# A change to a kernel

A Trainium2 kernel in raw Bass. Each change is traced through the code before it is run; then its result is given, and at the end why.

## The inputs

The reference program's inputs, by name, type and shape:

~~~text
L0_attn_x: float32 [8, 512, 256]
L0_attn_W_qkv: float32 [256, 768]
L0_attn_b_qkv: float32 [768]
L0_attn_W_proj: float32 [256, 256]
L0_attn_b_proj: float32 [256]
L0_ffn_gate_w: float32 [7, 256]
L0_ffn_expert_bias: float32 [7]
L0_ffn_sw1: float32 [256, 256]
L0_ffn_sb1: float32 [256]
L0_ffn_sw2: float32 [256, 256]
L0_ffn_sb2: float32 [256]
L0_ffn_rw1: float32 [7, 256, 256]
L0_ffn_rb1: float32 [7, 256]
L0_ffn_rw2: float32 [7, 256, 256]
L0_ffn_rb2: float32 [7, 256]
~~~

## The kernel

This version passes the check below. Parts that the changes do not touch are left out, as marked.

~~~python
# ... lines 1 to 3 stand in the diff
from concourse import mybir
F32 = mybir.dt.float32
F32R = mybir.dt.float32r
U32 = mybir.dt.uint32
I32 = mybir.dt.int32
ALU = mybir.AluOpType
ACT = mybir.ActivationFunctionType
AX = mybir.AxisListType
P = 128
B, T, C = 8, 512, 256
HEADS = 16
DH = C // HEADS
TT = T // P
NT = B * TT
CH = C // P
HH = HEADS // CH
DIST = [0] + [1 << k for k in range(T.bit_length() - 1)]
ND = len(DIST)
E = 7
SHARED = E
EPS = 1e-5
SCALE = DH ** -0.5
ROW = C + 2
BLIND = 2
TILES_B = 12
RT = (B - BLIND) * TILES_B
SLOTS = RT * P
# ... lines 31 to 44 stand in the diff
def constants():
    c = np.zeros((P, NCONST), np.float32)
    p = np.arange(P)
    def put(name, v):
# ... lines 49 to 55 stand in the diff
    put("ones", np.ones((1, P)))
    put("edges", np.arange(NT)[None] * P)
    put("tile_no", np.arange(RT)[None])
    put("lane", p[:, None])
    put("rank0", (E - 1 - np.arange(E))[None])
    put("expert", np.arange(E)[None])
    put("token2", 2 * (np.arange(NT)[None] * P + p[:, None]))
    put("row_expert", np.where(p < 2 * E, p % E, -1)[:, None])
# ... lines 64 to 70 stand in the diff
            s[d, :, ch // DH, d, ch] = 1.0
    return c, s.reshape(P, 8 * P)
def batch_plan(routed):
    steps = []
    for i in range(TILES_B + 3 if routed else 0):
        steps += [("down", i - 3)] if 0 <= i - 3 < TILES_B else []
# ... lines 77 to 99 stand in the diff
    for _ in range(2 if _s[0] == "turn" else 1 if _s[0] in ("qkv", "shared_up", "shared_down", "pv", "project") else 0):
        USE.setdefault(_s, []).append(sum(map(len, USE.values())))
USES = sum(map(len, USE.values()))
BANKS = 3
assert USES % BANKS == 0
BANK_USES = USES // BANKS
def build(nc, x, w_qkv, b_qkv, w_proj, bias_rows, gate_t, expert_bias, w1, w2, sb1, consts, spread,
# ... lines 107 to 112 left out
    with ExitStack() as ctx:
        def sb(name, shape, dt=F32):
            return ctx.enter_context(nc.sbuf_tensor(name, shape, dt))
        def bank(name):
            return ctx.enter_context(nc.psum_tensor(name, [P, 512], F32))
        def sem(name):
            return ctx.enter_context(nc.semaphore(name))
        rows = sb("rows", [P, NT, ROW])
        xnt = sb("xnt", [P, B, CH * T])
# ... lines 122 to 125 left out
        sp_r = sb("sp_r", [P, 8, P], F32R)
# ... lines 127 to 129 left out
        gate = sb("gate", [P, CH, E])
# ... lines 131 to 134 left out
        qkv = sb("qkv", [P, 6, T])
        prod = sb("prod", [P, RING, T])
        part = sb("part", [P, 2, T])
        acc = sb("acc", [P, CH, T])
# ... lines 139 to 147 left out
        ys = sb("ys", [P, 2, C])
        pick = sb("pick", [16, 4, P], F32R)
        home = sb("home", [P, 4], U32)
        homef = sb("homef", [P, 2])
        lg = part[:].rearrange("p a b -> p (a b)")[:, 0:NT * E].rearrange("p (t e) -> p t e", e=E)
        weight = sb("weight", [P, 2, NT])
        where = sb("where", [P, 2, NT], U32)
        where_pad = sb("where_pad", [P, E + TAIL], U32)
# ... lines 156 to 182 stand in the diff
        logit_done, lg_done = sem("logit_done"), sem("lg_done")
        brow_done, brow_in = sem("brow_done"), sem("brow_in")
        rank_done, count_done, gap_done, exp_done = map(sem, ("rank_done", "count_done", "gap_done", "exp_done"))
        route_done, pad_done = sem("route_done"), sem("pad_done")
        scattered = sem("scattered")
        d_full = [sem(f"d_full{i}") for i in range(BANKS)]
# ... lines 189 to 195 stand in the diff
        hs_h, hs_l = sem("hs_h"), sem("hs_l")
        sh_stored = sem("sh_stored")
        xs_in = [sem("xs_in0"), sem("xs_in1")]
        tx_done, xs_hi, xs_lo = sem("tx_done"), sem("xs_hi"), sem("xs_lo")
        up_done, gelu_done = sem("up_done"), sem("gelu_done")
        th_done, hr_hi, hr_lo = sem("th_done"), sem("hr_hi"), sem("hr_lo")
        down_done, y_made = sem("down_done"), sem("y_made")
        y_out = [sem("y_out0"), sem("y_out1")]
        home_f, home_done, pick_done = sem("home_f"), sem("home_done"), sem("pick_done")
        dve_done = sem("dve_done")
        act_turn, pool_turn, dve_turn, sp_turn = map(sem, ("act_turn", "pool_turn", "dve_turn", "sp_turn"))
        c_in = [sem("c_in0"), sem("c_in1")]
        g_parts, silu_done, sg_done, o_made = sem("g_parts"), sem("silu_done"), sem("sg_done"), sem("o_made")
        c_out = [sem("c_out0"), sem("c_out1")]
        def chunk_list():
# ... lines 211 to 225 stand in the diff
        def hold(eng, turn, s, v):
            eng.wait_ge(s, v)
            if turn is not None and not isinstance(v, int):
                eng.sem_inc(turn, 1)
        def drained(eng, turn, b, use):
            hold(eng, turn, d_free[use % BANKS], b * BANK_USES + use // BANKS + 2)
        def use_of(kind, i, j=0):
# ... lines 233 to 240 left out
        def _(sp):
            for b in range(2):
                sp.dma_start(rows[:, b * TT:(b + 1) * TT, 0:C], x_b[b]).then_inc(x_in[b], 16)
            sp.dma_start(cst[:], consts).then_inc(small_in, 16)
            sp.dma_start(bqkv[:], b_qkv).then_inc(small_in, 16)
            sp.dma_start(bs1[:], sb1).then_inc(small_in, 16)
            sp.dma_start(gate[:], gate_t.rearrange("(c p) e -> p c e", p=P)).then_inc(small_in, 16)
            sp.dma_start(ebias[:], expert_bias.rearrange("(a e) -> a e", a=1).to_broadcast([P, E])).then_inc(small_in, 16)
            sp.dma_start(sco[0:16].rearrange("p a b c -> p (a b c)")[:, 0:256], bias_rows[:, 0:C]).then_inc(brow_in, 16)
            sp.dma_start(prb[0:16].rearrange("p a b c -> p (a b c)")[:, 0:256], bias_rows[:, C:2 * C]).then_inc(brow_in, 16)
# ... lines 251 to 258 stand in the diff
                    drained(sp, sp_turn, b, use_of("shared_down", i))
                sp.dma_start(shared_b[bass.ds(b, 1)].rearrange("a p t c -> p (a t) c"), sh_out).then_inc(sh_stored, 16)
            sp.wait_ge(scattered, 16 * (2 * NT + E + TAIL - 4))
            for n in range(2):
                sp.wait_ge(y_out[n], 32)
            with sp.Fori(BLIND, B) as b:
                for kind, i in batch_plan(True):
# ... lines 266 to 271 left out
                    if kind == "shared_down" and i == 1:
                        for j in range(2):
                            drained(sp, sp_turn, b, use_of("shared_down", j))
                        sp.dma_start(shared_b[bass.ds(b, 1)].rearrange("a p t c -> p (a t) c"), sh_out)\
                            .then_inc(sh_stored, 16)
            sp.wait_ge(sh_stored, 16 * (B + 1))
            for n in range(2):
                sp.wait_ge(y_out[n], 16 * (RT // 2 + 2))
            with sp.Fori(0, B // 2) as g:
                for n in range(2):
                    hold(sp, sp_turn, c_out[n], g * 16 + 16)
                    cx, csh, cy = comb(n)
                    b = g * 2 + n
                    sp.dma_start(cx, x_b[bass.ds(b, 1)].rearrange("a p t c -> p (a t) c")).then_inc(c_in[n], 16)
                    sp.dma_start(csh, shared_b[bass.ds(b, 1)].rearrange("a p t c -> p (a t) c")).then_inc(c_in[n], 16)
                    sp.dma_start(cy, routed_b[bass.ds(b, 1)].rearrange("a p t c -> p (a t) c")).then_inc(c_in[n], 16)
            for n in range(2):
                sp.wait_ge(c_out[n], 16 * (B // 2 + 1))
# ... lines 290 to 337 stand in the diff
                                           ALU.subtract).then_inc(p_l, 1)
                    if kind == "pv" and i % ND:
                        h, d = i // ND, i % ND
                        n = h * (ND - 1) + d - 1
                        lo = DIST[d]
                        if d == 1:
                            drained(pool, None, b, use_of("pv", i - 1))
                        pool.wait_ge(part_added, b * 18 + n + 2)
                        drained(pool, None, b, use_of("pv", i))
                        pool.tensor_tensor(acc[:, h, lo:T], acc[:, h, lo:T], part[:, n % 2, lo:T],
                                           ALU.add).then_inc(part_added, 1)
                    if kind == "tx":
                        m = m0 + i
                        pool.wait_ge(down_done, m + 1)
                        pool.sem_inc(pool_turn, 1)
                        pool.tensor_copy(pick[:, i % 4, :], tile_row[:, bass.ds(m, 1)].to_broadcast([16, P]))\
                            .then_inc(pick_done, 1)
                    if kind == "down":
                        m = m0 + i
                        pool.wait_ge(home_done, m + 3)
                        pool.wait_ge(y_made, m + 2)
                        pool.sem_inc(pool_turn, 1)
                        pool.indirect_dma_start(
# ... lines 361 to 370 stand in the diff
                    cx, csh, cy = comb(n)
                    pool.wait_ge(silu_done, b + 1)
                    pool.tensor_tensor(cy[:, :, 0:C], csh, xnt[:, bass.ds(b, 1), :].rearrange("p a (t c) -> p (a t) c", c=C),
                                       ALU.mult).then_inc(sg_done, 1)
        @block.scalar
        def _(act):
# ... lines 377 to 383 stand in the diff
                src, hi, lo = chunks[n]
                act.wait_ge(raw_in[n % RING], 16 * (n // RING + 1))
# ... lines 386 to 398 stand in the diff
            act.activation(weight[:, 1, :], rk[7][:, 0:NT], ACT.Exp).then_inc(exp_done, 1)
            def batch(b, routed):
                def full(use):
                    wait(d_full[use % BANKS], b * BANK_USES + use // BANKS + 1)
                    return bank_d[use % BANKS], d_free[use % BANKS]
                m0 = (b - BLIND) * TILES_B
                for kind, i in batch_plan(routed):
                    if kind == "split":
                        act.activation(t_h[:].rearrange("p c n -> p (c n)"),
                                       xnt[:, bass.ds(b, 1), :].rearrange("p a n -> p (a n)"), ACT.Copy).then_inc(split_h, 1)
                    if kind == "qkv":
                        half, which = divmod(i, 3)
                        src, free = full(USE[kind, i][0])
                        act.activation(qkv[:, i, :], src[:], ACT.Identity,
                                       bias=bqkv[:, which * CH + half:which * CH + half + 1]).then_inc(free, 1)
                    if kind == "shared_up":
                        src, free = full(USE[kind, i][0])
                        wait(sh_stored, b * 16 + 16)
                        act.activation(hs[:, i, :], src[:], ACT.Gelu, bias=bs1[:, i:i + 1]).then_inc(free, 1)
                        if i == 1:
                            for j in range(2):
                                drained(act, act_turn, b, use_of(kind, j))
                            act.activation(t_h[:], hs[:], ACT.Copy).then_inc(hs_h, 1)
                    if kind == "shared_down":
                        src, free = full(USE[kind, i][0])
# ... lines 424 to 429 stand in the diff
                    if kind == "turn":
                        wait(normed, b * 2 + i + 1)
                        act.activation(phl[:, :, :, 0, :], prb[:], ACT.Copy).then_inc(p_h, 1)
                        for j, use in enumerate(USE[kind, i]):
                            src, free = full(use)
                            act.activation(turned[:, i, j, :], src[:], ACT.Copy).then_inc(free, 1)
                    if kind == "mix_split":
                        wait(part_added, b * 18 + 20)
                        act.activation(t_h[:], acc[:], ACT.Copy).then_inc(mix_h, 1)
                    if kind == "project":
                        src, free = full(USE[kind, i][0])
                        act.activation(xnt[:, bass.ds(b, 1), i * T:(i + 1) * T].rearrange("p a n -> p (a n)"),
                                       src[:], ACT.Copy).then_inc(free, 1)
                    m = m0 + i
                    if kind == "tx":
                        wait(tx_done, m + 3)
                        wait(up_done, m + 1)
                        act.activation(xs_h[:].rearrange("p c n -> p (c n)"), bank_tx[:, 0:C], ACT.Copy).then_inc(xs_hi, 1)
                    if kind == "up":
                        wait(up_done, m + 2)
                        wait(th_done, m + 1)
                        act.activation(hr[:], bank_up[:, 0:C], ACT.Gelu).then_inc(gelu_done, 1)
# ... lines 452 to 455 left out
                    if kind == "down":
                        wait(down_done, m + 5)
                        wait(y_out[i % 2], 16 * ((b - BLIND) * (TILES_B // 2) + i // 2 + 2))
                        act.activation(ys[:, i % 2, :], bank_down[:, 0:C], ACT.Copy).then_inc(y_made, 1)
# ... lines 460 to 463 left out
            act.sem_inc(c_out[0], 16)
            act.sem_inc(c_out[1], 16)
            with act.Fori(0, B // 2) as g:
                for n in range(2):
                    b = g * 2 + n
                    cx, csh, cy = comb(n)
                    wait(g_parts, b * 8 + 8)
                    act.activation(csh, cy[:, :, C:2 * C], ACT.Silu).then_inc(silu_done, 1)
                    wait(o_made, b + 1)
                    act.dma_start(out_b[bass.ds(b, 1)].rearrange("a p t c -> p (a t) c"), cx).then_inc(c_out[n], 16)
        @block.vector
        def _(dve):
            count = [0]
            def step(ins, base=None):
                count[0] += 1
# ... lines 479 to 485 stand in the diff
                r = raw[0:16].rearrange("p a b c -> p (a b c)")[:, 0:C]
                dst = brow[:, j * C:(j + 1) * C]
                tmp = part[0:16, 0, j * C:(j + 1) * C]
                step(dve.tensor_copy(dst, r))
                step(dve.tensor_tensor(tmp, r, dst.bitcast(F32), ALU.subtract))
                step(dve.tensor_scalar(tmp, tmp, k("row_lo")[0:16], None, ALU.mult))
                step(dve.scalar_tensor_tensor(dst, dst.bitcast(F32), k("row_hi")[0:16], tmp, ALU.mult, ALU.add))
            step(dve.tensor_scalar(part[0:16, 1, 0:P], k("ones")[0:16], k("row_expert")[0:16], None, ALU.mult))
            step(dve.tensor_scalar(dense_pick[:], part[0:16, 1, 0:P], -1.0, None, ALU.is_equal))
# ... lines 495 to 523 stand in the diff
                return a.rearrange("p (a e) -> p a e", a=1).to_broadcast([P, NT, E])
            rank, win, sel1, sel2, slot, tmp, total = map(te, rk[0:7])
            small = rk[7]
            step(dve.tensor_copy(rank, row_e(k("rank0"))))
            for s in range(1, E):
                step(dve.tensor_tensor(win[:, :, 0:E - s], lg[:, :, 0:E - s], lg[:, :, s:E], ALU.is_ge))
# ... lines 530 to 533 left out
            dve.tensor_tensor(win, sel1, sel2, ALU.add).then_inc(rank_done, 1)
# ... lines 535 to 538 left out
            dve.tensor_tensor(small[:, 0:NT], weight[:, 1, :], weight[:, 0, :], ALU.subtract).then_inc(gap_done, 1)
# ... lines 540 to 545 left out
                step(dve.tensor_tensor_scan(tmp[:, :, e], k("ones")[:, 0:NT], total[:, :, e], 0.0, ALU.mult, ALU.add))
# ... lines 547 to 559 left out
            step(dve.tensor_tensor_scan(end, k("ones")[:, 0:E], tiles, 0.0, ALU.mult, ALU.add))
# ... lines 561 to 577 left out
            step(dve.tensor_tensor(over, pad[:, 0:E], end, ALU.is_ge))
            step(dve.scalar_tensor_tensor(pad[:, 0:E], over, FAR, pad[:, 0:E], ALU.mult, ALU.add))
            step(dve.tensor_scalar(pad[:, E:], k("tail"), end[:, E - 1:E], None, ALU.add))
            step(dve.tensor_copy(where_pad[:], pad))
            dve.wait_ge(exp_done, 1)
            step(dve.tensor_scalar(small[:, 0:NT], weight[:, 1, :], 1.0, None, ALU.add))
# ... lines 584 to 590 stand in the diff
                origin = b * per + start if not isinstance(b, int) else None
                def mark(ins):
                    step(ins, origin)
                def full(use):
                    dve.wait_ge(d_full[use % BANKS], b * BANK_USES + use // BANKS + 1)
                    return bank_d[use % BANKS], d_free[use % BANKS]
                m0 = (b - BLIND) * TILES_B
                for kind, i in batch_plan(routed):
# ... lines 599 to 605 left out
                    if kind in ("product", "product_rest"):
                        for j in range(2):
                            drained(dve, None, b, use_of("qkv", 3 * i + j))
                        for d in range(ND)[:RING] if kind == "product" else range(ND)[RING:]:
                            lo = DIST[d]
                            n = i * ND + d
                            dve.wait_ge(prod_used, b * 2 * ND + n + 1)
# ... lines 613 to 619 stand in the diff
                        dve.wait_ge(s_free, b * 2 + i + 2)
                        mark(dve.tensor_reduce(red[:, 0], sco[:].rearrange("p t d h -> p t h d"), AX.X, ALU.max))
                        dve.tensor_tensor(sco[:], sco[:],
                                          red[:, 0:1].rearrange("p a t h -> p t a h").to_broadcast([P, TT, ND, HH]),
                                          ALU.subtract).then_inc(shifted, 1)
                    if kind == "soft_norm":
# ... lines 626 to 628 left out
                        dve.tensor_tensor(prb[:], prb[:],
                                          red[:, 2:3].rearrange("p a t h -> p t a h").to_broadcast([P, TT, ND, HH]),
                                          ALU.mult).then_inc(normed, 1)
                    if kind == "shared_up" and i == 1:
                        dve.wait_ge(hs_h, b + 1)
                        dve.tensor_tensor(t_l[:], hs[:], t_h[:].bitcast(F32), ALU.subtract).then_inc(hs_l, 1)
                    if kind == "pv":
                        h, d = i // ND, i % ND
                        lo = DIST[d]
                        src, free = full(USE[kind, i][0])
                        if d == 0:
                            dve.wait_ge(sh_stored, b * 16 + 32)
                            dve.wait_ge(mix_l, b + 1)
                            drained(dve, None, b, use_of("qkv", 3 * h + 2))
                            dve.tensor_tensor(acc[:, h, :], src[:], qkv[:, 3 * h + 2, :], ALU.mult).then_inc(free, 1)
                        else:
                            n = h * (ND - 1) + d - 1
                            dve.wait_ge(part_added, b * 18 + n + 1)
                            at = lo % 2
# ... lines 648 to 674 left out
            dve.sem_inc(mix_l, 1)
# ... lines 676 to 680 left out
            with dve.Fori(0, B // 2) as g:
                for n in range(2):
# ... lines 683 to 685 left out
                    for j in range(2):
                        for t in range(TT):
# ... lines 688 to 690 left out
                            ins = dve.scalar_tensor_tensor(half, half, w, other, ALU.mult, ALU.add)
                            ins.then_inc(g_parts, 1)
                        dve.wait_ge(g_parts, b * 8 + j * 4 + 4)
                    dve.wait_ge(sg_done, b + 1)
                    dve.tensor_tensor(cx, cx, cy[:, :, 0:C], ALU.add).then_inc(o_made, 1)
        @block.tensor
# ... lines 697 to 729 stand in the diff
                    for a, w in ((0, 0), (0, 1), (1, 0)):
                        mm = pe.matmul(dst, left[a](c), right[w](c), start=first and n == 0,
                                       stop=last and n == 3 * CH - 1)
                        n += 1
                return mm
            def batch(b, routed):
# ... lines 736 to 741 left out
                for kind, i in batch_plan(routed):
# ... lines 743 to 756 left out
                    if kind in ("shared_down", "project"):
# ... lines 758 to 765 left out
                        for j in range(2):
                            s = slice((2 * i + j) * P, (2 * i + j + 1) * P)
                            o = dst[:, j * C:(j + 1) * C]
                            three(o, [lambda c: t_h[:, c, s], lambda c: t_l[:, c, s]], [wh, wl], last=False)
                            mm = pe.matmul(o, dense_pick[:], bias, start=False, stop=True)
                        mm.then_inc(fullsem, 1)
                    if kind == "scores":
                        pe.wait_ge(s_free, b * 2 + i + 1)
# ... lines 774 to 784 stand in the diff
                        for j, use in enumerate(USE[kind, i]):
                            dst, fullsem = take(use)
                            n0 = (0, SECOND * 2 * HH)[j]
                            for t in range(TT):
                                mm = pe.transpose(dst[:, t * P:(t + 1) * P], flat[:, t, n0:n0 + P], ident)
                            mm.then_inc(fullsem, 1)
                    if kind == "pv":
                        h, d = i // ND, i % ND
                        if d == 0:
                            for j in range(2):
                                drained(pe, None, b, use_of("turn", h, j))
                        dst, fullsem = take(USE[kind, i][0])
                        lo = DIST[d] // 2 * 2
# ... lines 798 to 800 left out
                    if kind == "tx":
                        pe.wait_ge(xs_in[i % 2], 16 * ((b - BLIND) * (TILES_B // 2) + i // 2 + 1))
                        pe.wait_ge(xs_lo, m + 1)
                        for c in range(CH):
                            mm = pe.transpose(bank_tx[:, c * P:(c + 1) * P], xs[:, i % 2, c * P:(c + 1) * P], ident)
                        mm.then_inc(tx_done, 1)
                    if kind == "th":
                        pe.wait_ge(gelu_done, m + 2)
                        pe.wait_ge(hr_lo, m + 1)
                        for c in range(CH):
                            mm = pe.transpose(bank_th[:, c * P:(c + 1) * P], hr[:, c * P:(c + 1) * P], ident)
# ... lines 812 to 834 left out
def kernel(L0_attn_x, L0_attn_W_qkv, L0_attn_b_qkv, L0_attn_W_proj, L0_attn_b_proj, L0_ffn_gate_w,
# ... lines 836 to 841 left out
    a["b_qkv"] = np.asarray(L0_attn_b_qkv).reshape(-1, P).T
    a["sb1"] = np.asarray(L0_ffn_sb1).reshape(-1, P).T
    a["gate_t"] = np.asarray(L0_ffn_gate_w).T
    a["w1"] = np.concatenate([np.asarray(L0_ffn_rw1), np.asarray(L0_ffn_sw1)[None]])
    a["w2"] = np.concatenate([np.asarray(L0_ffn_rw2), np.asarray(L0_ffn_sw2)[None]])
    routed = np.concatenate([np.asarray(L0_ffn_rb1), np.asarray(L0_ffn_rb2)], axis=1)
# ... lines 848 to 854 stand in the diff
        args[name] = nc.dram_tensor(f"in_{name}", v.shape, F32, kind="ExternalInput").ap()
    args["out"] = nc.dram_tensor("out_x", (B, T, C), F32, kind="ExternalOutput").ap()
    args["slots_dram"] = nc.dram_tensor("slots", (SLOTS, ROW), F32, kind="Internal").ap()
    args["routed_dram"] = nc.dram_tensor("routed", (2 * B * T, C), F32, kind="Internal").ap()
    args["shared_dram"] = nc.dram_tensor("shared", (B * T, C), F32, kind="Internal").ap()
    build(nc, **args)
    r = run_bass_kernel_spmd(nc, [arrays], core_ids=[0])
    return r.results[0]["out_x"]
~~~

## The check

Each version is built for the chip and then run in the instruction-level simulator with its race detector on. The run must end, and the outputs must be finite and agree with the reference within bounds. A version can fail by a data race, a semaphore race, a deadlock, NaN or inf, wrong values, a read of memory that it has not written, or a refusal by the build. The simulator fills memory that was never written with NaN and refuses most reads of bytes that still belong to an earlier tile.

## Change 1, to the kernel above

~~~diff
--- before.py
+++ after.py
@@ -1,3 +1,4 @@
+import itertools
 from contextlib import ExitStack
 import numpy as np
 import concourse.bass as bass
@@ -31,14 +32,15 @@
 TAIL = SLOTS // P - 2 * NT
 FAR = 1.0e6
 SECOND = ND - 8
+SENDS_FIRST = 22
 RING = 4
 assert RT >= 2 * NT + E - 1 and 128 * 8 == P * 8
 CONST = {}
 _at = 0
-for _name, _n in (("ident", P), ("head_sum", HH), ("mask", TT * ND), ("before", P), ("ones", P),
+for _name, _n in (("ident", P), ("head_sum", 2 * (ND - 1) * HH + HH), ("mask", TT * ND), ("before", P), ("ones", P),
                   ("edges", NT), ("tile_no", RT), ("lane", 1), ("rank0", E), ("expert", E),
                   ("token2", NT), ("row_expert", 1), ("row_hi", 1), ("row_lo", 1), ("tail", TAIL),
-                  ("minus_half", TT)):
+                  ("minus_half", NT)):
     CONST[_name] = (_at, _n)
     _at += _n
 NCONST = _at
@@ -49,7 +51,7 @@
         at, n = CONST[name]
         c[:, at:at + n] = np.broadcast_to(np.asarray(v, np.float32), (P, n))
     put("ident", np.eye(P))
-    put("head_sum", (p[:, None] // DH == np.arange(HH)[None, :]))
+    put("head_sum", (p[:, None] // DH == np.arange(2 * (ND - 1) * HH + HH)[None, :] - (ND - 1) * HH))
     tok = np.arange(TT)[None, :, None] * P + p[:, None, None]
     put("mask", np.where(tok >= np.array(DIST)[None, None, :], 0.0, -1e30).reshape(P, -1))
     put("before", p[:, None] < p[None, :])
@@ -64,7 +66,7 @@
     put("row_hi", ((p < E) | (p == 2 * E))[:, None])
     put("row_lo", (((p >= E) & (p < 2 * E)) | (p == 2 * E + 1))[:, None])
     put("tail", np.arange(TAIL)[None] * P + p[:, None])
-    put("minus_half", np.full((1, TT), -0.5))
+    put("minus_half", np.full((1, NT), -0.5))
     s = np.zeros((8, 2, HH, 8, P), np.float32)
     for d in range(8):
         for ch in range(P):
@@ -77,23 +79,21 @@
         steps += [("th", i - 2)] if 0 <= i - 2 < TILES_B else []
         steps += [("up", i - 1)] if 0 <= i - 1 < TILES_B else []
         steps += [("tx", i)] if i < TILES_B else []
-    plan = [("split", 0)] + [("qkv", i) for i in range(3)] + [("product", 0), ("product_rest", 0)]
+    def fill(n):
+        taken = steps[:n]
+        del steps[:n]
+        return taken
+    plan = [("split", 0)] + fill(3)
+    plan += [("qkv", i) for i in range(2)] + [("product", 0)] + [("qkv", 2), ("product_rest", 0)]
     plan += [("qkv", i) for i in range(3, 6)]
-    plan += [("shared_up", 0), ("shared_up", 1)]
-    plan += [("scores", 0), ("product", 1), ("soft_max", 0)]
-    plan += steps[:9]
-    plan += [("shared_down", 0), ("shared_down", 1)]
-    plan += [("product_rest", 1), ("scores", 1), ("soft_norm", 0), ("turn", 0), ("soft_max", 1)]
-    steps = steps[9:]
-    rest = max(0, len(steps) - 2 * ND)
-    for h in range(CH):
-        for i in range(ND):
-            plan += [("pv", h * ND + i)]
-            if h == 0 and i == 0:
-                plan += [("soft_norm", 1), ("turn", 1)]
-            plan += steps[:1]
-            steps = steps[1:]
-    plan += [("mix_split", 0)] + steps + [("project", 0), ("project", 1)]
+    plan += [("scores", 0), ("score_turn", 0), ("shared_up", 0), ("product", 1), ("soft_max", 0), ("shared_up", 1)]
+    plan += fill(4)
+    plan += [("product_rest", 1), ("scores", 1), ("score_turn", 1), ("soft_norm", 0)]
+    plan += [("shared_down", 0), ("shared_down", 1), ("turn", 0), ("soft_max", 1)]
+    plan += fill(3) + [("soft_norm", 1), ("turn", 1)]
+    for n in range(CH * ND):
+        plan += [("pv", n)] + fill(2 if n % 2 else 1)
+    plan += [("mix_split", 0)] + fill(len(steps)) + [("project", 0), ("project", 1)]
     return plan
 USE = {}
 for _s in [s for s in batch_plan(False)]:
@@ -156,27 +156,32 @@
         tile_ef = sb("tile_ef", [P, RT])
         tile_ei = sb("tile_ei", [1, RT], I32)
         tile_row = sb("tile_row", [16, RT])
-        stats = sb("stats", [P, TT, 6])
-        mv = sb("mv", [P, TT, 2])
-        rstd = sb("rstd", [P, 2, TT])
+        ysf = ys[:].rearrange("p a b -> p (a b)")
+        mv = ysf[:, 0:2 * NT].rearrange("p (t a) -> p t a", a=2)
+        rstd = ysf[:, 2 * NT:4 * NT].rearrange("p (a t) -> p a t", a=2)
+        stats = ysf[:, 4 * NT:4 * NT + 6 * TT].rearrange("p (t a) -> p t a", a=6)
         def k(name):
             at, n = CONST[name]
             return cst[:, at:at + n]
         ident = k("ident")
         qf = qkv[:].rearrange("p a b -> p (a b)")
         rk = [qf[:, 1024 + i * 256:1024 + (i + 1) * 256] for i in range(8)]
-        xt_f = qkv[:, 0:CH, :]
-        xr = acc[:].rearrange("p c (t n) -> p (c t) n", n=C)
-        sh_out = xr
+        xt_f = [qkv[:, 0:CH, :], qkv[:, CH:2 * CH, :]]
+        sh_rows = acc[:].rearrange("p c (t n) -> p (c t) n", n=C)
+        xr = [sh_rows, qkv[:, 4:6, :].rearrange("p c (t n) -> p (c t) n", n=C)]
+        score_t = part
+        sh_out = sh_rows
         hs = acc
         zpad = xs[:, 0, :]
         bank_d = [bank(f"bank_d{i}") for i in range(BANKS)]
         bank_s, bank_tx, bank_up, bank_th, bank_down = map(
             bank, ("bank_s", "bank_tx", "bank_up", "bank_th", "bank_down"))
+        xt_bank = [bank_d[0:2], [bank_d[2], bank_th]]
+        logit_bank = [bank_s, bank_up]
         x_in = [sem(f"x_in{i}") for i in range(B)]
         small_in = sem("small_in")
         raw_in = [sem(f"raw_in{i}") for i in range(RING)]
-        hi_made, lo_made = sem("hi_made"), sem("lo_made")
+        hi_made, lo_early, lo_late = sem("hi_made"), sem("lo_early"), sem("lo_late")
         mv_done, rstd_done, pool_ve = sem("mv_done"), sem("rstd_done"), sem("pool_ve")
         xr_done, rows_done = sem("xr_done"), sem("rows_done")
         t_done, xt_done = sem("t_done"), sem("xt_done")
@@ -189,7 +194,7 @@
         d_free = [sem(f"d_free{i}") for i in range(BANKS)]
         split_h, split_l = sem("split_h"), sem("split_l")
         prod_ready, prod_used = sem("prod_ready"), sem("prod_used")
-        s_free = sem("s_free")
+        s_free, sums_out, s_full = map(sem, ("s_free", "sums_out", "s_full"))
         shifted, exped, normed, p_h, p_l = map(sem, ("shifted", "exped", "normed", "p_h", "p_l"))
         part_added = sem("part_added")
         mix_h, mix_l = sem("mix_h"), sem("mix_l")
@@ -211,15 +216,15 @@
             wq = w_qkv.rearrange("(c p) n -> p c n", p=P)
             for h in range(3):
                 yield (wq[:, :, h * C:(h + 1) * C], wqkv_h[:, :, h * C:(h + 1) * C], wqkv_l[:, :, h * C:(h + 1) * C])
-            for h in range(2):
-                yield (spread[:, h * 512:(h + 1) * 512], sp_r[:, 4 * h:4 * h + 4, :], None)
             yield (w_proj.rearrange("(c p) n -> p c n", p=P), wp_h[:], wp_l[:])
             for e in [SHARED] + list(range(E)):
                 yield (w1[e].rearrange("(c p) n -> p c n", p=P), w1_h[:, e], w1_l[:, e])
                 yield (w2[e].rearrange("(c p) n -> p c n", p=P), w2_h[:, e], w2_l[:, e])
         chunks = list(chunk_list())
+        chunks += [(spread[:, h * 512:(h + 1) * 512], sp_r[:, 4 * h:4 * h + 4, :], None) for h in range(2)]
         NCH = len(chunks)
-        EARLY = 8
+        EARLY = 6
+        LOWS = NCH - 2
         def staged(n, like):
             a = prod[:, n % RING, :]
             return a.rearrange("p (c n) -> p c n", c=like.shape[1]) if len(like.shape) == 3 else a
@@ -251,8 +256,12 @@
             for b in range(2, B):
                 sp.dma_start(rows[:, b * TT:(b + 1) * TT, 0:C], x_b[b]).then_inc(x_in[b], 16)
             for n, (src, hi, lo) in enumerate(chunks):
-                if n >= RING:
-                    sp.wait_ge(lo_made, n - RING + 1)
+                m = n - RING
+                if m >= 0:
+                    if m < EARLY:
+                        sp.wait_ge(lo_early, m + 1)
+                    else:
+                        sp.wait_ge(lo_late, m - EARLY + 1)
                 sp.dma_start(staged(n, src), src).then_inc(raw_in[n % RING], 16)
             with sp.Fori(0, BLIND) as b:
                 for i in range(2):
@@ -290,48 +299,41 @@
         @block.gpsimd
         def _(pool):
             pool.sem_inc(part_added, 2)
-            pool.sem_inc(rows_done, 1)
+            pool.sem_inc(rows_done, 2)
             pool.wait_ge(small_in, 80)
-            def low(n):
+            pool.wait_ge(mv_done, NT)
+            pool.tensor_scalar(rstd[:, 0, :], mv[:, :, 1], EPS, None, ALU.add).then_inc(pool_ve, 1)
+            pool.wait_ge(pool_ve, 1)
+            pool.tensor_tensor(rstd[:, 1, :], rstd[:, 0, :], k("minus_half"), ALU.pow).then_inc(rstd_done, 1)
+            with pool.Fori(0, B // 2) as g:
+                for n in range(2):
+                    b = g * 2 + n
+                    hold(pool, pool_turn, xr_done, b * TT + TT)
+                    pool.tensor_copy(rows[:, bass.ds(b * TT, TT), 0:C], xr[n]).then_inc(rows_done, 1)
+            for n in range(EARLY, LOWS):
                 src, hi, lo = chunks[n]
                 pool.wait_ge(hi_made, n + 1)
-                if lo is None:
-                    pool.wait_ge(lo_made, n)
-                    pool.sem_inc(lo_made, 1)
-                else:
-                    pool.tensor_tensor(lo, staged(n, hi), hi.bitcast(F32), ALU.subtract).then_inc(lo_made, 1)
-            for n in range(EARLY):
-                low(n)
-            with pool.Fori(0, B) as b:
-                pool.wait_ge(mv_done, b * TT + TT)
-                pool.sem_inc(pool_turn, 1)
-                pool.tensor_scalar(rstd[:, 0, :], mv[:, :, 1], EPS, None, ALU.add).then_inc(pool_ve, 1)
-                pool.wait_ge(pool_ve, b + 1)
-                pool.tensor_tensor(rstd[:, 1, :], rstd[:, 0, :], k("minus_half"), ALU.pow).then_inc(rstd_done, 1)
-                pool.wait_ge(xr_done, b * TT + TT)
-                pool.sem_inc(pool_turn, 1)
-                pool.tensor_copy(rows[:, bass.ds(b * TT, TT), 0:C], xr).then_inc(rows_done, 1)
-            for n in range(EARLY, NCH):
-                low(n)
-            pool.wait_ge(rows_done, B + 1)
+                pool.tensor_tensor(lo, staged(n, hi), hi.bitcast(F32), ALU.subtract).then_inc(lo_late, 1)
             pool.memset(zpad[:], 0.0).then_inc(pad_done, 1)
             pool.wait_ge(pad_done, 1)
             pool.memset(zpad[:, C:C + 1], FAR).then_inc(pad_done, 1)
             pool.wait_ge(route_done, 1)
-            for t in range(NT):
-                for j in range(2):
-                    pool.indirect_dma_start(
-                        slots_dram, bass.IndirectOffsetOnAxis(ap=where[:, j, t:t + 1], axis=0),
-                        rows[:, t, :], None, bounds_check=SLOTS - 1, oob_is_err=False).then_inc(scattered, 16)
+            pool.wait_ge(rows_done, B + 2)
             pool.wait_ge(pad_done, 2)
-            for n in range(E + TAIL):
-                pool.indirect_dma_start(
-                    slots_dram, bass.IndirectOffsetOnAxis(ap=where_pad[:, n:n + 1], axis=0),
-                    zpad, None, bounds_check=SLOTS - 1, oob_is_err=False)\
-                    .then_inc(y_out[n % 2] if n < 4 else scattered, 16)
-            def batch(b, routed):
+            def send(n):
+                if n < 2 * NT:
+                    at, src, signal = where[:, n % 2, n // 2:n // 2 + 1], rows[:, n // 2, :], scattered
+                else:
+                    n -= 2 * NT
+                    at, src, signal = where_pad[:, n:n + 1], zpad, y_out[n % 2] if n < 4 else scattered
+                pool.indirect_dma_start(slots_dram, bass.IndirectOffsetOnAxis(ap=at, axis=0), src, None,
+                                        bounds_check=SLOTS - 1, oob_is_err=False).then_inc(signal, 16)
+            def batch(b, routed, sends):
                 m0 = (b - BLIND) * TILES_B
                 for kind, i in batch_plan(routed):
+                    if kind == "pv":
+                        for n in itertools.islice(sends, 1):
+                            send(n)
                     if kind == "turn":
                         pool.wait_ge(p_h, b * 2 + i + 1)
                         pool.tensor_tensor(phl[:, :, :, 1, :], prb[:], phl[:, :, :, 0, :].bitcast(F32),
@@ -361,10 +363,15 @@
                             routed_dram, bass.IndirectOffsetOnAxis(ap=home[:, i % 4:i % 4 + 1], axis=0),
                             ys[:, i % 2, :], None, bounds_check=2 * NT * P - 1, oob_is_err=False)\
                             .then_inc(y_out[i % 2], 16)
-            with pool.Fori(0, BLIND) as b:
-                batch(b, False)
+            sends = iter(range(2 * NT + E + TAIL))
+            for b in range(BLIND):
+                for n in itertools.islice(sends, SENDS_FIRST):
+                    send(n)
+                batch(b, False, sends)
+            for n in sends:
+                send(n)
             with pool.Fori(BLIND, B) as b:
-                batch(b, True)
+                batch(b, True, iter(()))
             with pool.Fori(0, B // 2) as g:
                 for n in range(2):
                     b = g * 2 + n
@@ -377,7 +384,7 @@
             def wait(s, v):
                 hold(act, act_turn, s, v)
             act.sem_inc(sh_stored, 16)
-            act.sem_inc(xt_done, 1)
+            act.sem_inc(xt_done, 2 * CH * 2)
             act.sem_inc(gelu_done, 1)
             act.sem_inc(y_made, 1)
             def high(n):
@@ -386,13 +393,16 @@
                 act.activation(hi, staged(n, hi), ACT.Copy).then_inc(hi_made, 1)
             for n in range(EARLY):
                 high(n)
-            with act.Fori(0, B) as b:
-                for c in range(CH):
-                    wait(t_done, b * CH + c + 1)
+            with act.Fori(0, B // 2) as g:
+                for n in range(2):
+                    b = g * 2 + n
+                    wait(t_done, b * CH + CH)
                     wait(logit_done, b + 1)
-                    act.activation(xt_f[:, c, :], bank_d[c][:], ACT.Copy).then_inc(xt_done, 1)
-                    act.activation(xnt[:, bass.ds(b, 1), c * T:(c + 1) * T].rearrange("p a n -> p (a n)"),
-                                   bank_d[c][:], ACT.Copy).then_inc(xt_done, 1)
+                    for c in range(CH):
+                        act.activation(xt_f[n][:, c, :], xt_bank[n][c][:], ACT.Copy).then_inc(xt_done, 1)
+                    for c in range(CH):
+                        act.activation(xnt[:, bass.ds(b, 1), c * T:(c + 1) * T].rearrange("p a n -> p (a n)"),
+                                       xt_bank[n][c][:], ACT.Copy).then_inc(xt_done, 1)
             for n in range(EARLY, NCH):
                 high(n)
             act.wait_ge(gap_done, 1)
@@ -424,6 +434,9 @@
                         wait(hs_l, b + 1)
                         act.activation(sh_out[:, 2 * i:2 * i + 2, :].rearrange("p t c -> p (t c)"), src[:], ACT.Copy)\
                             .then_inc(free, 1)
+                    if kind == "score_turn":
+                        wait(prod_used, b * 2 * ND + (i + 1) * ND + RING)
+                        act.activation(score_t[0:ND * HH, i, :], bank_s[0:ND * HH, :], ACT.Copy).then_inc(sums_out, 1)
                     if kind == "soft_norm":
                         wait(shifted, b * 2 + i + 1)
                         act.activation(prb[:], sco[:], ACT.Exp, scale=SCALE).then_inc(exped, 1)
@@ -479,7 +492,9 @@
                 ins.then_inc(dve_done, 1)
                 dve.wait_ge(dve_done, count[0] if base is None else base + count[0])
             dve.sem_inc(s_free, 1)
-            dve.sem_inc(lg_done, 1)
+            dve.sem_inc(lg_done, 2)
+            def mv_of(b, t, what):
+                return mv[:, bass.ds(b * TT + t, 1), 0] if what == 0 else rstd[:, 1, bass.ds(b * TT + t, 1)]
             dve.wait_ge(small_in, 80)
             dve.wait_ge(brow_in, 32)
             for j, raw in enumerate((sco, prb)):
@@ -495,29 +510,39 @@
             before = count[0]
             for b in range(B):
                 dve.wait_ge(x_in[b], 16)
-            with dve.Fori(0, B) as b:
-                count[0] = 0
+                if b:
+                    dve.wait_ge(mv_done, b * TT)
                 for t in range(TT):
-                    at = rows[:, bass.ds(b * TT + t, 1), 0:C].rearrange("p a n -> p (a n)")
-                    dve.bn_stats(stats[:, t, :], at).then_inc(dve_done, 1)
-                hold(dve, dve_turn, dve_done, b * TT + (before + TT))
+                    count[0] += 1
+                    dve.bn_stats(stats[:, t, :], rows[:, b * TT + t, 0:C]).then_inc(dve_done, 1)
+                dve.wait_ge(dve_done, count[0])
                 for t in range(TT):
-                    dve.bn_aggr(mv[:, t, :], stats[:, t, :]).then_inc(mv_done, 1)
-                dve.wait_ge(mv_done, b * TT + TT)
-                dve.wait_ge(rstd_done, b + 1)
-                dve.wait_ge(rows_done, b + 1)
-                for t in range(TT):
-                    at = rows[:, bass.ds(b * TT + t, 1), 0:C].rearrange("p a n -> p (a n)")
-                    dve.tensor_scalar(xr[:, t, :], at, mv[:, t, 0:1], rstd[:, 1, t:t + 1], ALU.subtract, ALU.mult)\
-                        .then_inc(xr_done, 1)
-                dve.wait_ge(logit_done, b + 2)
+                    dve.bn_aggr(mv[:, b * TT + t, :], stats[:, t, :]).then_inc(mv_done, 1)
+            for n in range(EARLY):
+                src, hi, lo = chunks[n]
+                dve.wait_ge(hi_made, n + 1)
+                dve.tensor_tensor(lo, staged(n, hi), hi.bitcast(F32), ALU.subtract).then_inc(lo_early, 1)
+            dve.wait_ge(mv_done, NT)
+            dve.wait_ge(rstd_done, 1)
+            def logits(b, n):
+                dve.wait_ge(logit_done, b + 3)
                 dve.tensor_tensor(lg[:, bass.ds(b * TT, TT), :],
-                                  bank_s[:, 0:TT * 8].rearrange("p (t e) -> p t e", e=8)[:, :, 0:E],
+                                  logit_bank[n][:, 0:TT * 8].rearrange("p (t e) -> p t e", e=8)[:, :, 0:E],
                                   ebias[:].rearrange("p (a e) -> p a e", a=1).to_broadcast([P, TT, E]), ALU.add)\
                     .then_inc(lg_done, 1)
-            count[0] = before + B * TT
-            dve.wait_ge(lg_done, B + 1)
-            dve.wait_ge(rows_done, B + 1)
+            with dve.Fori(0, B // 2) as g:
+                for n in range(2):
+                    b = g * 2 + n
+                    dve.wait_ge(rows_done, b + 1)
+                    dve.wait_ge(t_done, b * CH + 1)
+                    for t in range(TT):
+                        at = rows[:, bass.ds(b * TT + t, 1), 0:C].rearrange("p a n -> p (a n)")
+                        dve.tensor_scalar(xr[n][:, t, :], at, mv_of(b, t, 0), mv_of(b, t, 1),
+                                          ALU.subtract, ALU.mult).then_inc(xr_done, 1)
+                for n in range(2):
+                    logits(g * 2 + n, n)
+            dve.wait_ge(lg_done, B + 2)
+            dve.wait_ge(rows_done, B + 2)
             def te(a):
                 return a[:, 0:NT * E].rearrange("p (t e) -> p t e", e=E)
             def row_e(a):
@@ -584,7 +609,8 @@
             step(dve.reciprocal(weight[:, 0, :], small[:, 0:NT]))
             dve.tensor_tensor(weight[:, 1, :], weight[:, 1, :], weight[:, 0, :], ALU.mult).then_inc(route_done, 1)
             dve.wait_ge(route_done, 1)
-            dve.wait_ge(lo_made, NCH)
+            dve.wait_ge(lo_late, LOWS - EARLY)
+            dve.wait_ge(hi_made, NCH)
             base_n = count[0]
             def batch(b, routed, per, start):
                 count[0] = 0
@@ -613,7 +639,7 @@
                             dve.tensor_tensor(prod[:, n % RING, lo:T], qkv[:, 3 * i, lo:T], qkv[:, 3 * i + 1, 0:T - lo],
                                               ALU.mult).then_inc(prod_ready, 1)
                     if kind == "soft_max":
-                        dve.wait_ge(prod_used, b * 2 * ND + (i + 1) * ND + RING)
+                        dve.wait_ge(s_full, b * 2 + i + 1)
                         s4 = bank_s[:, 0:TT * ND * HH].rearrange("p (t d h) -> p t d h", d=ND, h=HH)
                         msk = k("mask").rearrange("p (t d a) -> p t d a", d=ND, a=1).to_broadcast([P, TT, ND, HH])
                         dve.tensor_tensor(sco[:], s4, msk, ALU.add).then_inc(s_free, 1)
@@ -697,33 +723,41 @@
         def _(pe):
             for i in range(BANKS):
                 pe.sem_inc(d_free[i], 1)
-            pe.sem_inc(logit_done, 1)
+            pe.sem_inc(logit_done, 2)
+            pe.sem_inc(t_done, 2 * CH)
             pe.sem_inc(prod_used, RING)
             pe.sem_inc(tx_done, 2)
             pe.sem_inc(up_done, 1)
             pe.sem_inc(th_done, 1)
             pe.sem_inc(down_done, 4)
             pe.wait_ge(small_in, 80)
-            with pe.Fori(0, B) as b:
-                pe.wait_ge(xr_done, b * TT + TT)
-                pe.wait_ge(xt_done, b * 2 * CH + 1)
-                for c in range(CH):
+            with pe.Fori(0, B // 2) as g:
+                for n in range(2):
+                    b = g * 2 + n
+                    pe.wait_ge(xr_done, b * TT + TT)
+                    pe.wait_ge(xt_done, b * 2 * CH + 1)
+                    for c in range(CH):
+                        for t in range(TT):
+                            last = pe.transpose(xt_bank[n][c][:, t * P:(t + 1) * P], xr[n][:, t, c * P:(c + 1) * P],
+                                                ident)
+                        last.then_inc(t_done, 1)
+                for n in range(2):
+                    b = g * 2 + n
+                    pe.wait_ge(xt_done, b * 2 * CH + 4 * CH + CH)
+                    pe.wait_ge(lg_done, b + 1)
                     for t in range(TT):
-                        last = pe.transpose(bank_d[c][:, t * P:(t + 1) * P], xr[:, t, c * P:(c + 1) * P], ident)
-                    last.then_inc(t_done, 1)
-                pe.wait_ge(xt_done, b * 2 * CH + 2 * CH + 1)
-                pe.wait_ge(lg_done, b + 1)
-                for t in range(TT):
-                    for c in range(CH):
-                        last = pe.matmul(bank_s[:, t * 8:t * 8 + E], xt_f[:, c, t * P:(t + 1) * P], gate[:, c, :],
-                                         start=c == 0, stop=c == CH - 1)
-                last.then_inc(logit_done, 1)
+                        for c in range(CH):
+                            last = pe.matmul(logit_bank[n][:, t * 8:t * 8 + E], xt_f[n][:, c, t * P:(t + 1) * P],
+                                             gate[:, c, :], start=c == 0, stop=c == CH - 1)
+                    last.then_inc(logit_done, 1)
             pe.wait_ge(rank_done, 1)
             win = rk[1][:, 0:NT * E]
             pe.matmul(bank_s[:, 0:NT * E], k("before"), win, start=True, stop=True).then_inc(count_done, 1)
             pe.matmul(bank_tx[:, 0:NT * E], k("ones"), win, start=True, stop=True).then_inc(count_done, 1)
             pe.wait_ge(route_done, 1)
-            pe.wait_ge(lo_made, NCH)
+            pe.wait_ge(lo_early, EARLY)
+            pe.wait_ge(lo_late, LOWS - EARLY)
+            pe.wait_ge(hi_made, NCH)
             def three(dst, left, right, first=True, last=True):
                 n = 0
                 for c in range(CH):
@@ -774,11 +808,17 @@
                         for d in range(ND):
                             n = i * ND + d
                             pe.wait_ge(prod_ready, b * 2 * ND + n + 1)
-                            for t in range(TT):
-                                at = (t * ND + d) * HH
-                                mm = pe.matmul(bank_s[:, at:at + HH], prod[:, n % RING, t * P:(t + 1) * P],
-                                               k("head_sum"), start=True, stop=True)
-                            mm.then_inc(prod_used, 1)
+                            lo = DIST[d]
+                            at = (ND - 1 - d) * HH
+                            pe.matmul(bank_s[0:ND * HH, lo:T], k("head_sum")[:, at:at + ND * HH],
+                                      prod[:, n % RING, lo:T], start=d == 0, stop=d == ND - 1).then_inc(prod_used, 1)
+                    if kind == "score_turn":
+                        pe.wait_ge(sums_out, b * 2 + i + 1)
+                        for t in range(TT):
+                            at = t * ND * HH
+                            mm = pe.transpose(bank_s[:, at:at + ND * HH], score_t[0:ND * HH, i, t * P:(t + 1) * P],
+                                              ident[0:ND * HH, 0:ND * HH])
+                        mm.then_inc(s_full, 1)
                     if kind == "turn":
                         pe.wait_ge(p_l, b * 2 + i + 1)
                         flat = phl[:].rearrange("p t d a h -> p t (d a h)").bitcast(F32)
@@ -848,7 +888,7 @@
     dense = np.concatenate([np.asarray(L0_attn_b_proj), np.asarray(L0_ffn_sb2)])[None]
     a["bias_rows"] = np.concatenate([routed, routed, dense, dense])
     a["consts"], a["spread"] = constants()
-    nc = bacc.Bacc("TRN2", target_bir_lowering=False, num_devices=1, dynamic_dma_scratch_size=8192)
+    nc = bacc.Bacc("TRN2", target_bir_lowering=False, num_devices=1, dynamic_dma_scratch_size=7168)
     arrays, args = {}, {}
     for name, v in a.items():
         arrays[f"in_{name}"] = np.ascontiguousarray(v)
~~~

### Trace

1. Hunks in order.
- Header, constants: `head_sum` widens to 152 columns, `minus_half` to NT.
- `batch_plan`: new order, `fill`, new kind `score_turn`.
- Buffers: `mv`, `rstd`, `stats` move into `ys`; `xt_f`, `xr`, `xt_bank` and `logit_bank` become pairs; `score_t = part`.
- Semaphores: `lo_made` splits into `lo_early` and `lo_late`; `sums_out` and `s_full` are new; `EARLY = 6`, spread chunks go last.
- SP: waits on the split lows.
- Pool: one rstd, row copies, late lows, sends spread over two unrolled batches.
- ACT: `xt_done` starts at 8, the bank copies are re-looped, `score_turn` is added.
- DVE: statistics unrolled, early lows, paired normalisation and logits.
- PE: `logit_done` starts at 2, `t_done` at 4; paired loops; wide score matmul plus transpose.
- DMA scratch goes from 8192 to 7168.

2. Constants. T = 512 gives ND = 10, HH = 8, ND*HH = 80. The slice starts at (9-d)*8, so d=0 takes 72:152 and d=9 takes 0:80. Column j of the slice matches head j - 8d, so head h of distance d lands on PSUM row 8d+h. Layout is right.

3. Score accumulation. d=0 has `start=True` over columns 0:512, and later d add over `lo:T`. One bank, one group, 80 rows. Per the Trainium skill's PSUM page, the first matmul clears the bank on the quadrants it writes, and the rest add. Columns below lo keep a zero from d=0, then receive the mask. The transposes write 4*80 = 320 columns after `sums_out`, when ACT has read the bank. `s_full` gates DVE and `s_free` gates the next group. This holds.

4. Is `score_t = part` free? For b ≥ 1, ACT has passed `wait(part_added, b * 18 + 20)` in the previous `mix_split`, so Pool's reads are over. For b=0, ACT waits on `prod_used`, which follows DVE's products and therefore the routing use of `part`. DVE reaches `pv` after `s_full` for both halves. Closed.

5. Plan. Steps total 48; fills take 3+4+3 = 10, the pv loop 30, the tail 8. Uses are 6+2+2+4+20+2 = 36, divisible by 3. `product_rest` 0, n=4, waits `prod_used` 5, met by the first score matmul. PE reaches that after qkv 3..5, which ACT frees without DVE. No cycle there. `soft_norm` 1 reuses `prb` after ACT's `full(use)` in turn 0, which follows Pool's `p_l`.

6. Chunks. 3+1+16 = 20 split chunks and 2 spread ones: NCH = 22, LOWS = 20. SP's last m is 17 and waits `lo_late` 12 of 14. m=5 waits `lo_early` 6 of 6. DVE and PE wait `hi_made` 22 before prod is used as products. Closed.

7. Sends. NT = 32, TAIL = 8: 64+15 = 79. Batch 0 sends 22+20, batch 1 22+15 and the rest is empty. `scattered` gets 75 increments, the count SP waits for; each `y_out` gets 2. `zpad` lies in `xs`, reloaded only after those waits.

8. Space. Constants grow by 172*4 = 688 bytes; the three removed tensors free 160 and the scratch 1024. The sum shrinks. How the builder treats 7168 is not printed.

9. Statistics. `stats` for b > 0 is rewritten after `dve.wait_ge(mv_done, b * TT)`. mv fills 0:64 of `ysf`, rstd 64:128, stats 128:152, with no overlap inside 512. Pool waits `mv_done` 32 and DVE waits `rstd_done`.

10. Normalisation loop, DVE side. `rows_done` starts at 2: for b=2, waiting 3 means the copy of b=0 is over. `t_done` starts at 4: `dve.wait_ge(t_done, b * CH + 1)` at b=2 waits 5, only the first c of b=0. Is the second c still reading `xr[0]`? DVE already passed `logits(0, 0)`, `wait_ge(logit_done, 3)`. PE's logit matmul follows both transposes, and the skill's TensorE page says matmuls complete in program order. This one closes.

11. Same loop, ACT side. PE first executes `pe.sem_inc(t_done, 2 * CH)`, so `t_done` = 4 before any transpose. The transposes of b=0 bring it to 6, those of b to 2b+6. ACT does `wait(t_done, b * CH + CH)`:
- b=0 waits 2, already met by the starting 4;
- b=1 waits 4, already met;
- b=2 waits 6, met when b=0 is transposed;
- b=7 waits 16, met at b=5 (2*5+6 = 16).
ACT is two batches early throughout.

12. Does another wait hold ACT? `wait(logit_done, b + 1)`: start is 2, so b=0 waits 1 and b=1 waits 2, both met. For b=2 it waits 3, which means logits of b=0 only. Before the loop ACT has only `high(n)` for n in 0..5, waiting on `raw_in`. None of this follows the transposes of b. So `act.activation(xt_f[n][:, c, :], xt_bank[n][c][:], ACT.Copy)` at b=0 reads `bank_d[0]` with nothing between it and PE's write.

13. Can PE be ahead by time? PE waits `xr_done` 4, after DVE's early lows, which need `hi_made` 6 from ACT, after `rstd_done`, and after DVE's normalisation. ACT enters its loop directly after its sixth `high`. The read comes before the write, and PE's `xt_done >= 1` is met by the starting 8. ACT-read against PE-write on one bank and quadrants is unordered, which the PSUM page names as a collision if the two come at the same time.

14. PE side of the bank. For b=3 it waits `xt_done` 13. After b=1 the full value is 16, and PE's logits of b=1 asked only for 14, the `xt_f` copies. The `xnt` copies of b=1 from `xt_bank[1]` can still be running when PE transposes b=3 there. A second unordered pair.

15. Weighing. The first fault met is ACT's read of `bank_d` in the `xt_bank` copies, certain on every schedule since the count is short by 2*CH. Expected report: a race on PSUM between ACT and PE. The same early read would take unwritten bytes (G) or carry NaN (E) if the simulator looks at contents before it looks at order. The race is the more direct name, and step 14 adds another of the same kind. Forecast: the version fails, with a data race.

Verdict before the run: it fails with a data race (chance of passing: 4 in 100).

### Result

The version read memory that it had not written, or went out of bounds.

~~~text
RuntimeError: Attempt to read data for psum tensor bank_d0 (id: 1) accessed memory that's uninitialized
~~~

## Why change 1 failed

Another version passed the same check. Against the failing version:

~~~diff
--- before.py
+++ after.py
@@ -396,7 +396,7 @@
             with act.Fori(0, B // 2) as g:
                 for n in range(2):
                     b = g * 2 + n
-                    wait(t_done, b * CH + CH)
+                    wait(t_done, b * CH + 3 * CH)
                     wait(logit_done, b + 1)
                     for c in range(CH):
                         act.activation(xt_f[n][:, c, :], xt_bank[n][c][:], ACT.Copy).then_inc(xt_done, 1)
@@ -534,7 +534,7 @@
                 for n in range(2):
                     b = g * 2 + n
                     dve.wait_ge(rows_done, b + 1)
-                    dve.wait_ge(t_done, b * CH + 1)
+                    dve.wait_ge(t_done, b * CH + CH)
                     for t in range(TT):
                         at = rows[:, bass.ds(b * TT + t, 1), 0:C].rearrange("p a n -> p (a n)")
                         dve.tensor_scalar(xr[n][:, t, :], at, mv_of(b, t, 0), mv_of(b, t, 1),
@@ -735,7 +735,7 @@
                 for n in range(2):
                     b = g * 2 + n
                     pe.wait_ge(xr_done, b * TT + TT)
-                    pe.wait_ge(xt_done, b * 2 * CH + 1)
+                    pe.wait_ge(xt_done, b * 2 * CH + 2 * CH)
                     for c in range(CH):
                         for t in range(TT):
                             last = pe.transpose(xt_bank[n][c][:, t * P:(t + 1) * P], xr[n][:, t, c * P:(c + 1) * P],
~~~

The change adds `pe.sem_inc(t_done, 2 * CH)`, so `t_done` starts at 4, and batch b's transposes bring it to 2b+6. ACT still asks for `wait(t_done, b * CH + CH)`, which is 2b+2. For b=0 that is 2, already met by the starting credit. `wait(logit_done, b + 1)` asks for 1 and `logit_done` starts at 2.

After its six `high(n)` calls, ACT therefore goes straight to `act.activation(xt_f[n][:, c, :], xt_bank[n][c][:], ACT.Copy)` with n=0, c=0, whose source is `bank_d[0]`. PE's first transpose into it needs `xr_done` 4. DVE reaches that only after `hi_made` 6, its early lows and the normalisation. The bank is unwritten when ACT reads it, and the message names `bank_d0`.

The rule comes from the code: a wait for data must count the semaphore's starting credit on top of the producer's increments. The message shows that the simulator refuses a read of unwritten PSUM.

`wait(t_done, b * CH + 3 * CH)` asks for 2b+6, exactly the value after both transposes of b. That cures the fault. On a chip (not run) ACT would copy leftover PSUM data, since the Trainium skill's PSUM page says nothing resets it within a process. `xt_f` and `xnt` would be wrong, and where the copy overlapped a transpose in one bank and quadrant it could raise `PSUM_COLLISION`.

The trace in hindsight. Steps 11 to 13 reached the cause with the right numbers. The error is in step 15, which called the race "the more direct name" and ranked the unwritten read below it. Step 13 had already concluded "The read comes before the write": DVE's `dve.wait_ge(hi_made, n + 1)` up to 6 puts PE's first write behind ACT's last early `high`, while ACT enters its loop at once. With that order, the first event is a read of a bank that no instruction has touched, and the check as printed lists such a read as a failure of its own. The step assumed, without grounds, that the checker would report missing order before missing contents.

The second fault, in step 14, recounts correctly: for b=3 PE asks `xt_done` for 13, PE's logits of b=1 asked for 14, and the full value is 16. The passing version does not have it: `b * 2 * CH + 2 * CH` asks for 16. No run shows that fault by itself (not run).

To carry over. When a change gives a semaphore a starting credit to double-buffer a loop, recompute the consumer's first wait as well as the producer's. If the credit alone meets it, the consumer's read comes before the producer's first write, and no instruction has touched the buffer by then, forecast a read of unwritten memory before a race.
